# Two-layer GNN kernel: layer-0 dense steps interleaved with batched square roots, and the layer-1 bias product and w1 cuts rescheduled

A Trainium2 kernel in raw Bass, reviewed for correctness before it was run.

## The reference

~~~python
import numpy as np
import jax
import jax.numpy as jnp
def _softmax(x, axis=-1):
    return jax.nn.softmax(x, axis=axis)
def _gelu(x):
    return jax.nn.gelu(x, approximate=True)
def _silu(x):
    return jax.nn.silu(x)
def _sigmoid(x):
    return jax.nn.sigmoid(x)
def _layernorm(x, axis=-1, eps=1e-05):
    m = jnp.mean(x, axis=axis, keepdims=True)
    v = jnp.var(x, axis=axis, keepdims=True)
    return (x - m) / jnp.sqrt(v + eps)
def _scatter_add(tgt, idx, src, axis=0):
    return tgt.at[idx].add(src)
def _segment_sum(src, seg, n):
    return jax.ops.segment_sum(src, seg, n)
kernel_name = 'mk_gnn_preln_d2_gnn_r8_d3d61d'
def setup_inputs(seed: int=0):
    np.random.seed(seed)
    _w = jnp.asarray
    def _rec_inputs():
        import jax
        import jax.numpy as jnp
        _gk = jax.random.key(seed)
        x = 0.5 + 0.2886 * jax.random.normal(jax.random.fold_in(_gk, 1), (1250, 1024), jnp.float32)
        src = jax.random.randint(jax.random.fold_in(_gk, 2), (20000,), 0, 1250, jnp.int32)
        dst = jax.random.randint(jax.random.fold_in(_gk, 3), (20000,), 0, 1250, jnp.int32)
        _o = jnp.argsort(dst, stable=True)
        src = src[_o]
        dst = dst[_o]
        edge_weight = jax.random.uniform(jax.random.fold_in(_gk, 12), (20000,), jnp.float32, 0.0, 0.999998)
        return (x, src, dst, edge_weight)
    x, src, dst, edge_weight = _rec_inputs()
    def _L0_gnn_setup():
        import jax, jax.numpy as jnp
        import numpy as np
        N_NODES = 6250
        N_EDGES = 100000
        IN_SIZE = 1024
        EMB = 500
        key = jax.random.key(seed)
        ks = jax.random.split(key, 9)
        x = jax.random.uniform(ks[0], (N_NODES, IN_SIZE), dtype=jnp.float32)
        edge_index = jax.random.randint(ks[1], (2, N_EDGES), 0, N_NODES, dtype=jnp.int32)
        edge_weight = jax.random.uniform(ks[2], (N_EDGES,), dtype=jnp.float32)
        s = 0.05
        wenc = jax.random.normal(ks[3], (EMB, IN_SIZE), dtype=jnp.float32) * s
        benc = jax.random.normal(ks[4], (EMB,), dtype=jnp.float32) * s
        wdec = jax.random.normal(ks[5], (IN_SIZE, EMB), dtype=jnp.float32) * s
        bdec = jax.random.normal(ks[6], (IN_SIZE,), dtype=jnp.float32) * s
        conv_weight = jax.random.normal(ks[7], (EMB, EMB), dtype=jnp.float32) * 0.1
        lin_weight = jax.random.normal(ks[8], (EMB, EMB), dtype=jnp.float32) * 0.1 + jnp.eye(EMB, dtype=jnp.float32)
        return {'x': x, 'edge_index': edge_index, 'edge_weight': edge_weight, 'wenc': wenc, 'benc': benc, 'wdec': wdec, 'bdec': bdec, 'conv_weight': conv_weight, 'lin_weight': lin_weight}
    _L0_gnn_all = _L0_gnn_setup()
    _L0_gnn_in = {k: v for k, v in _L0_gnn_all.items() if k in ('wenc', 'benc', 'wdec', 'bdec', 'conv_weight', 'lin_weight')}
    del _L0_gnn_all
    def _L1_gnn_setup():
        import jax, jax.numpy as jnp
        import numpy as np
        N = 2500
        E = 40000
        D_IN = 1024
        D_OUT = 1024
        key = jax.random.key(seed)
        k1, k2, k3, k4 = jax.random.split(key, 4)
        x = jax.random.normal(k1, (N, D_IN), dtype=jnp.float32)
        edge_index = jax.random.randint(k2, (2, E), 0, N, dtype=jnp.int64)
        W = jax.random.normal(k3, (D_OUT, D_IN), dtype=jnp.float32) * (1.0 / np.sqrt(D_IN))
        b = jax.random.normal(k4, (D_OUT,), dtype=jnp.float32) * 0.01
        return {'x': x, 'edge_index': edge_index, 'W': W, 'b': b}
    _L1_gnn_all = _L1_gnn_setup()
    _L1_gnn_in = {k: v for k, v in _L1_gnn_all.items() if k in ('W', 'b')}
    del _L1_gnn_all
    return {'x': x, 'src': src, 'dst': dst, 'edge_weight': edge_weight, 'L0_gnn_wenc': _L0_gnn_in['wenc'], 'L0_gnn_benc': _L0_gnn_in['benc'], 'L0_gnn_wdec': _L0_gnn_in['wdec'], 'L0_gnn_bdec': _L0_gnn_in['bdec'], 'L0_gnn_conv_weight': _L0_gnn_in['conv_weight'], 'L0_gnn_lin_weight': _L0_gnn_in['lin_weight'], 'L1_gnn_W': _L1_gnn_in['W'], 'L1_gnn_b': _L1_gnn_in['b']}
def reference(x, src, dst, edge_weight, L0_gnn_wenc, L0_gnn_benc, L0_gnn_wdec, L0_gnn_bdec, L0_gnn_conv_weight, L0_gnn_lin_weight, L1_gnn_W, L1_gnn_b):
    import jax
    import jax.numpy as jnp
    def _L0_gnn_ref(x, edge_index, edge_weight, wenc, benc, wdec, bdec, conv_weight, lin_weight):
        import jax, jax.numpy as jnp
        import numpy as np
        N_NODES = 6250
        N_EDGES = 100000
        IN_SIZE = 1024
        EMB = 500
        h = jax.nn.sigmoid(x @ wenc.T + benc)
        h2 = h @ conv_weight
        src, dst = (edge_index[0], edge_index[1])
        msgs = h2[src] * edge_weight[:, None]
        agg = jax.ops.segment_sum(msgs, dst, num_segments=x.shape[0])
        hout = agg + h @ lin_weight.T
        p = hout @ wdec.T + bdec
        return p
    def _L1_gnn_ref(x, edge_index, W, b):
        import jax, jax.numpy as jnp
        import numpy as np
        N = 2500
        E = 40000
        D_IN = 1024
        D_OUT = 1024
        num_nodes = x.shape[0]
        self_idx = jnp.arange(num_nodes, dtype=edge_index.dtype)
        ei = jnp.concatenate([edge_index, jnp.stack([self_idx, self_idx], axis=0)], axis=1)
        row, col = (ei[0], ei[1])
        h = jnp.einsum('nd,od->no', x, W) + b
        deg = jnp.zeros((num_nodes,), dtype=h.dtype).at[row].add(1.0)
        deg_inv_sqrt = deg ** (-0.5)
        norm = deg_inv_sqrt[row] * deg_inv_sqrt[col]
        msg = norm[:, None] * h[col]
        out = jax.ops.segment_sum(msg, row, num_segments=num_nodes)
        return out
    edge_index = jnp.stack([src, dst])
    h = jnp.maximum(_layernorm(x, axis=-1), 0.0)
    x = x + _L0_gnn_ref(h, edge_index, edge_weight, L0_gnn_wenc, L0_gnn_benc, L0_gnn_wdec, L0_gnn_bdec, L0_gnn_conv_weight, L0_gnn_lin_weight)
    h = jnp.maximum(_layernorm(x, axis=-1), 0.0)
    x = x + _L1_gnn_ref(h, edge_index, L1_gnn_W, L1_gnn_b)
    return x
_drawn_inputs = setup_inputs
def setup_inputs(seed=0):
    import zlib
    import numpy as np
    out = dict(_drawn_inputs(seed))
    spreads = {}
    factors = {'L0_gnn_benc': 2.943, 'L0_gnn_bdec': 8.0, 'L1_gnn_b': 64.0}
    for name, (base, spread) in spreads.items():
        noise = np.random.default_rng([zlib.crc32(name.encode()), seed]).standard_normal(out[name].shape)
        drawn = base * np.exp(spread * noise) if base else spread * noise
        out[name] = jnp.asarray(drawn.astype(out[name].dtype))
    for name, factor in factors.items():
        out[name] = (out[name] * factor).astype(out[name].dtype)
    return out
~~~

## The kernel before

This version passed the check below.

Parts that the change does not touch are left out, as marked.

~~~python
from contextlib import ExitStack
import concourse.bass as bass
from concourse import mybir
ALU = mybir.AluOpType
ACT = mybir.ActivationFunctionType
AX = mybir.AxisListType.X
F32 = mybir.dt.float32
F32R = mybir.dt.float32r
F16 = mybir.dt.float16
BF16 = mybir.dt.bfloat16
I32 = mybir.dt.int32
U32 = mybir.dt.uint32
NODES, D, F, EDGES = 1250, 1024, 500, 20000
P = 125
T = NODES // P
KD = D // 128
KF = F // P
W = 25
NW = NODES // W
WC = W * T
WT = P // W
B = 2 * P
NB = NODES // B
BW = B // W
ALIGN = 32
SLOTS = 4
ROW = SLOTS * 128
HC = EDGES // ALIGN // P
CH = EDGES // P
RING = 8
UNITS = 13
STG = 4
XBANKS = 6
AFTER = 3
LATE = 2
XRING = 3
FIRST = 4
ZRING = 9
HSCALE = 1024.0
MAGIC = 12582912.0
EPS = 1e-5
KEY, SLO, WHI, WLO = range(4)
def schedule():
    def turns(b):
        return [("norm", 2 * b), ("norm", 2 * b + 1)] + [("t", b, q) for q in range(KD // 2)]
    def encoder(b):
        return [("e", b, f) for f in range(KF)]
    steps = [("stats", 0), ("stats", 1), ("edges",), ("hot", 0), ("hot", 1)]
    dense = turns(0) + [("cut", "we", k) for k in range(KD)] + encoder(0)
    dense += [("stats", t) for t in range(2, 6)] + turns(1) + turns(2) + encoder(1)
    dense += [("stats", t) for t in range(6, T)] + turns(3) + encoder(2) + turns(4) + encoder(3)
    dense += [("cut", "wc", k) for k in range(KF)] + encoder(4)
    dense += [("load", "wl")]
    dense += [("g", t) for t in range(T - AFTER)]
    cost = {"stats": 1.2, "norm": 0.5, "cut": 0.6, "t": 0.6, "e": 2.5, "g": 3.0, "load": 0.0}
    total, spent, w = sum(cost[s[0]] for s in dense), 0.0, 0
    for s in dense + [("end",)]:
        while w < NW and (w * total <= spent * NW or s[0] == "end"):
            steps += [("win", w)] + [("hot", w + 2)] * (w + 2 < NW)
            w += 1
        if s[0] != "end":
            steps += [s]
            spent += cost[s[0]]
    steps += [("general",)]
    steps += [("raw", 0)]
    for i in range(AFTER):
        steps += [("cut", "wl", k) for k in range(KF) if k * AFTER // KF == i]
        steps += [("g", T - AFTER + i)]
    for n in range(NB):
        if n:
            steps += [("raw", n)]
        steps += [("unit", n, k) for k in range(T)] + [("s", n)]
        if n < 2:
            steps += [("degrees",), ("large",)][n:n + 1]
    steps += [("counts", 0)]
    steps += [("cut", "wd", k) for k in range(KF // 2)]
    steps += [("c", 0, q) for q in range(3)]
    steps += [("cut", "wd", k) for k in range(KF // 2, KF)]
    for t in range(T):
        steps += [("p", t), ("stats1", t)]
        k = t + 1 if t + 1 < T - LATE else T - LATE if t == T - 1 else None
        if k is not None:
            steps += [("counts", k)] + [("c", k, q) for q in range(3)]
        steps += [("norm1", t)]
        if t:
            steps += [("h1lo", t - 1)]
    for k in range(T - LATE + 1, T):
        steps += [("counts", k)] + [("c", k, q) for q in range(3)]
    steps += [("h1lo", T - 1), ("load", "w1")]
    steps += [("flag",), ("bias",)]
    for b in range(NB):
        for k in range(1 if b else 0, KD):
            if b == 0 and k >= KD // 2:
                steps += [("cut", "w1", k - KD // 2)]
            steps += [("z", b, k)]
        if b == 0:
            steps += [("cut", "w1", k) for k in range(KD // 2, KD)]
        if b + 1 < NB:
            steps += [("z", b + 1, 0)]
        steps += [("o", 2 * b + j) for j in range(2)]
    return steps
def build(nc, x, rows_src, rows_dst, rows_w, heads_dst, nat_src, nat_dst, nat_w,
          wenc, benc, wdec, bdec, wconv, wlin, w1, b1, out):
    adj = nc.dram_tensor("adj_scratch", (P, NW, 2 * WC), F32).ap()
    x1d = nc.dram_tensor("x1_scratch", (NODES, D), F32).ap()
    x_t = x.rearrange("(t p) d -> p t d", p=P)
    x1_t = x1d.rearrange("(t p) d -> p t d", p=P)
    out_t = out.rearrange("(t p) d -> p t d", p=P)
    STEPS = schedule()
    banks_of = {}
    accs, his, n_bank = {}, {}, 0
    for s in STEPS:
        if s[0] in "tegspczo" or s[0] in ("bias",):
            names = {"s": [(*s, f) for f in range(KF)] if s[0] == "s" else None,
                     "p": [(*s, i) for i in range(2)], "o": [(*s, i) for i in range(2)]}.get(s[0]) or [s]
            for g in names:
                accs[g] = len(accs)
                banks_of[g] = accs[g] % XBANKS
                if s[0] in "tgscz":
                    his[g] = len(his)
    cuts = {s: i for i, s in enumerate([s for s in STEPS if s[0] == "cut"])}
    with ExitStack() as ctx:
        base = (nc.sbuf_base + 31) // 32 * 32
        def at(name, shape, dt, off):
            assert base + off <= nc.sbuf_usable_end
            return nc.alloc_sbuf_tensor_at(name, shape, dt, offset=base + off)
        def sem(name):
            return ctx.enter_context(nc.semaphore(name))
        top = [0]
        def small(name, shape, dt):
# ... lines 131 to 133 left out
            off = top[0]
            top[0] += (n * (2 if dt in (F16, BF16) else 4) + 31) // 32 * 32
            return at(name, shape, dt, off)
        ident = small("ident", [128, 128], F32)
        lane = small("lane", [128, 128], F32)
# ... lines 139 to 142 left out
        benc_c = small("benc_c", [P, KF], F32)
        stats = small("stats", [P, 2, 2, 6], F32)
        mv = small("mv", [P, T, 2], F32)
        std = small("std", [P, T], F32)
        rstd = small("rstd", [P, T], F32)
        nbias = small("nbias", [P, T], F32)
# ... lines 149 to 156 left out
        degmax = small("degmax", [P, 1], F32)
        flag = small("flag", [1, 1], I32)
        epsc = small("epsc", [P, 1], F32)
        iota128 = small("iota128", [128, 128], F16)
        iota250 = small("iota250", [128, WC], F16)
# ... lines 162 to 168 left out
        CST = 20480
        assert top[0] <= CST, top[0]
        R1, R2, R3, R4, R5, R6, R7 = CST, 61440, 93440, 125440, 165440, 181440, 201920
        KEEP = 209920
        h0 = at("h0", [P, T, D], F32, R1)
        we = [at(f"we{i}", [128, KD, F], F32R, R2 + 16000 * i) for i in range(2)]
        h0T = [[at(f"h0T{b}{i}", [128, KD, B], F32R, R3 + 16000 * b + 8000 * i) for i in range(2)] for b in range(2)]
        hT = [at(f"hT{i}", [P, KF, NODES], F32R, R4 + 20000 * i) for i in range(2)]
        wc = [at(f"wc{i}", [P, KF, F], F32R, R5 + 8000 * i) for i in range(2)]
        sig = at("sig", [P, 2, B], F32, KEEP)
        ei = [at(f"ei{i}", [NW, ROW], I32, R4 + 2048 * i) for i in range(2)]
# ... lines 180 to 201 left out
        oW = R1 + 25024
        w1s = [at("w1_hi", [128, KD, D], F32R, oW), at("w1_lo", [128, KD, D], F32R, oW + 32768)]
        xo = at("xo", [P, 2, D], F32, oW + 65536)
        z = [at(f"z{i}", [128, ZRING, B], F32R, R5 + (4 * B * ZRING + 31) // 32 * 32 * i) for i in range(2)]
        bt = at("bt", [P, D], F32, R5 + 20000 + 20480)
        cut_of = {
            "we": (at("we_raw", [128, KD, F], F32, R2 + 16000), we),
            "wc": (at("wc_raw", [P, KF, F], F32, R5 + 8000), wc),
            "wl": (at("wl_raw", [P, KF, F], F32, R2 + 8000), wl),
            "wd": (at("wd_raw", [P, KF, D], F32, R1 + 40320), wd),
            "w1": (at("w1_raw", [128, KD, D], F32, oW + 32768), w1s),
        }
        assert oW + 65536 + 8192 <= R5 - 25024 - 20480 and R1 + 25024 + 12288 <= R1 + 40320
        bank = [ctx.enter_context(nc.psum_tensor(f"bank{i}", [128, 512], F32)) for i in range(8)]
        wbank = bank[XBANKS:]
        GEN_STEPS = 7
# ... lines 218 to 221 left out
        x_in = [sem(f"x_in{t}") for t in range(T)]
        cut_in = {n: sem(f"{n}_in") for n in ("we", "wc", "wl", "wd", "w1_first", "w1_second")}
        raw_in = [sem(f"raw_in{i}") for i in range(2)]
        craw_in = [sem(f"craw_in{i}") for i in range(2)]
# ... lines 226 to 250 left out
        cut_hi = sem("cut_hi")
        cut_ready = {n: sem(f"{n}_ready") for n in ("we", "wc", "wl", "wd", "w1")}
        sig_ready = sem("sig_ready")
        hT_hi_ready = sem("hT_hi_ready")
        mv_ready = sem("mv_ready")
        std_ready = sem("std_ready")
        deg_sums = sem("deg_sums")
        dsq_ready = sem("dsq_ready")
# ... lines 259 to 268 left out
        flag_acc = sem("flag_acc")
        flag_ready = sem("flag_ready")
        cb_ready = sem("cb_ready")
        bt_ready = sem("bt_ready")
        xo_ready = sem("xo_ready")
        gen_in = sem("gen_in")
        gen_fields = sem("gen_fields")
        gen_pair = sem("gen_pair")
        gen_used = sem("gen_used")
        gen_stage = sem("gen_stage")
        gen_out = sem("gen_out")
        gen_deg = sem("gen_deg")
        block = ctx.enter_context(nc.Block())
        def acc_done(eng, g):
            eng.wait_ge(acc_ready, accs[g] + 1)
        def hi_done(eng, g):
            eng.wait_ge(hi_ready, his[g] + 1)
        def read_done(eng, g):
            eng.wait_ge(bank_free, accs[g] + 1)
        def cut_done(eng, name, k):
            eng.wait_ge(cut_ready[name], k + 1)
        def cut_lo(eng, ops, s):
            raw_w, parts = cut_of[s[1]]
            eng.wait_ge(cut_hi, cuts[s] + 1)
            ops.tensor_tensor(parts[1][:, s[2], :], raw_w[:, s[2], :], parts[0][:, s[2], :].bitcast(F32),
                              ALU.subtract).then_inc(cut_ready[s[1]], 1)
        def loaded(eng, name, k):
            if name == "w1":
                name = "w1_first" if k < KD // 2 else "w1_second"
            eng.wait_ge(cut_in[name], 16)
        def z_free(eng, b, k):
            i = b * KD + k - ZRING
            if i >= 0:
                acc_done(eng, ("o", 2 * (i // KD) + 1, 1))
        def unit_free(eng, u):
            n, k = divmod(u, T)
            if k == T - 1:
                acc_done(eng, ("s", n, KF - 1))
            else:
                eng.wait_ge(unit_used, n * (T - 1) + k + 1)
        @block.sync
        def _(sp):
            sp.dma_start(heads_i[:], heads_dst).then_inc(heads_in, 16)
            for t in range(T):
                sp.dma_start(h0[:, t, :], x_t[:, t, :]).then_inc(x_in[t], 16)
                if t == 1:
                    sp.wait_ge(rows_in, 48)
                    sp.dma_start(cut_of["we"][0][:], wenc.rearrange("(k p) f -> p k f", p=128)).then_inc(cut_in["we"], 16)
            sp.dma_start(benc_c[:], benc).then_inc(small_in, 16)
            sp.dma_start(bd_bc[:], bdec.broadcast_to([P, D])).then_inc(small_in, 16)
            sp.dma_start(b1_bc[:], b1.broadcast_to([P, D])).then_inc(small_in, 16)
            sp.dma_start(cut_of["wc"][0][:], wconv.rearrange("(k p) f -> p k f", p=P)).then_inc(cut_in["wc"], 16)
            def load_raw(n):
                if n >= 2:
                    sp.wait_ge(unit_ready, T * (n - 1))
                sp.dma_start(raw[:, n % 2, :, :, :].rearrange("p w d s -> p w (d s)"),
                             adj[:, BW * n:BW * (n + 1), WC:2 * WC]).then_inc(raw_in[n % 2], 16)
            def load_x(t):
                if t >= XRING:
                    sp.wait_ge(h1_ready, t - XRING + 1)
                sp.dma_start(x1[:, t % XRING, :], x_t[:, t, :]).then_inc(xb_in[t % XRING], 16)
            def load_counts(k):
                if k >= 2:
                    acc_done(sp, ("c", k - 2, 2))
                sp.dma_start(craw[k % 2][:].rearrange("p w d s -> p w (d s)"),
                             adj[:, WT * k:WT * (k + 1), 0:WC]).then_inc(craw_in[k % 2], 16)
            for s in STEPS:
                if s[0] == "win":
                    w = s[1]
                    sp.wait_ge(stage_ready, w + 1)
                    sp.dma_start(adj[:, w, :], stage[:, w % STG, :]).then_inc(stage_out[w % STG], 16)
                elif s[0] == "general":
                    for i in range(STG):
                        sp.wait_ge(stage_out[i], 16 * len(range(i, NW, STG)))
                    sp.wait_ge(missed_ready, 1)
                    m = sp.value_load(missed[0:1, 0:1], min_val=0, max_val=1)
                    with sp.If(m != 0):
                        acc_done(sp, ("e", NB - 1, KF - 1))
                        for i, a in enumerate((nat_src, nat_dst)):
                            sp.dma_start(gen_i[i][:], a).then_inc(gen_in, 16)
                        sp.dma_start(gen[0][:], nat_w).then_inc(gen_in, 16)
                        sp.wait_ge(gen_out, 16 * NW)
                        sp.wait_ge(gen_deg, NW + 1)
                    sp.wait_ge(deg_sum, NW)
                elif s == ("load", "wl"):
                    acc_done(sp, ("e", NB - 1, KF - 1))
                    sp.dma_start(cut_of["wl"][0][:], wlin.rearrange("(k p) f -> p k f", p=P)).then_inc(cut_in["wl"], 16)
                elif s == ("load", "w1"):
                    acc_done(sp, ("p", T - 1, 1))
                    for h, name in enumerate(("w1_first", "w1_second")):
                        ks = slice(KD // 2 * h, KD // 2 * (h + 1))
                        sp.dma_start(cut_of["w1"][0][:, ks, :],
                                     w1.rearrange("(k p) f -> p k f", p=128)[:, ks, :]).then_inc(cut_in[name], 16)
                elif s[0] == "raw":
                    if s[1] == 0:
                        load_raw(0)
                    if s[1] + 1 < NB:
                        load_raw(s[1] + 1)
                elif s[0] == "s" and s[1] == NB - 1:
                    sp.wait_ge(unit_used, (NB - 1) * (T - 1) + 1)
                    sp.dma_start(cut_of["wd"][0][:], wdec.rearrange("(k p) f -> p k f", p=P)).then_inc(cut_in["wd"], 16)
                    load_counts(0)
                    acc_done(sp, ("s", NB - 1, KF - 1))
                    load_x(0)
                    load_counts(1)
                    load_x(1)
                    load_x(2)
                elif s[0] == "p":
                    t = s[1]
                    read_done(sp, ("p", t, 1))
                    sp.dma_start(x1_t[:, t, :], x1[:, t % XRING, :]).then_inc(x1_out[t % XRING], 16)
                elif s[0] == "h1lo":
                    if s[1] + XRING < T:
                        load_x(s[1] + XRING)
                elif s[0] == "c" and s[2] == 2 and s[1] + 2 < T:
                    load_counts(s[1] + 2)
                elif s[0] == "o":
                    t = s[1]
                    if t == 0:
                        for i in range(XRING):
                            sp.wait_ge(x1_out[i], 16 * len(range(i, T, XRING)))
                        sp.wait_ge(h1_ready, T)
                    if t >= 2:
                        sp.wait_ge(out_done[t % 2], 16 * (t // 2))
                    sp.dma_start(xo[:, t % 2, :], x1_t[:, t, :]).then_inc(xo_in[t % 2], 16)
                    if t >= 1:
                        read_done(sp, ("o", t - 1, 1))
                        sp.dma_start(out_t[:, t - 1, :], xo[:, (t - 1) % 2, :]).then_inc(out_done[(t - 1) % 2], 16)
            read_done(sp, ("o", T - 1, 1))
            sp.dma_start(out_t[:, T - 1, :], xo[:, (T - 1) % 2, :]).then_inc(out_done[(T - 1) % 2], 16)
            for i in range(2):
                sp.wait_ge(out_done[i], 16 * (T // 2))
        @block.gpsimd
        def _(pool):
# ... lines 403 to 410 left out
            iota(iota250[:], [[1, WC]], 0, 0)
            nc.gpsimd.memset(epsc[:], EPS).then_inc(iotas, 1)
            nc.gpsimd.memset(ones[:], 1.0).then_inc(iotas, 1)
            nc.gpsimd.memset(dacc[:], 0.0).then_inc(iotas, 1)
# ... lines 415 to 417 left out
            pool.wait_ge(iotas, 9)
            for s in STEPS:
                if s[0] == "cut" and s[1] in ("we", "wc", "wl"):
                    cut_lo(pool, nc.gpsimd, s)
                if s[0] == "e":
# ... lines 423 to 448 left out
                    pool.wait_ge(small_in, 48)
                    pool.wait_ge(xb_in[t % XRING], 16 * (t // XRING + 1))
                    nc.gpsimd.tensor_tensor(x1[:, t % XRING, :], x1[:, t % XRING, :], bd_bc[:], ALU.add).then_inc(xb_ready, 1)
                elif s[0] == "counts":
                    k = s[1]
                    pool.wait_ge(craw_in[k % 2], 16 * (k // 2 + 1))
                    diag = craw[k % 2][:, :, :, k].rearrange("p w d -> p (w d)")
                    nc.gpsimd.tensor_tensor(diag, diag, ident[0:P, 0:P], ALU.add).then_inc(diag_ready, 1)
                elif s[0] == "o":
                    t = s[1]
                    pool.wait_ge(xo_in[t % 2], 16 * (t // 2 + 1))
                    pool.wait_ge(bt_ready, t + 1)
                    nc.gpsimd.tensor_tensor(xo[:, t % 2, :], xo[:, t % 2, :], bt[:], ALU.add).then_inc(xo_ready, 1)
        @block.scalar
        def _(act):
            for s in STEPS:
                if s[0] == "norm":
                    t = s[1]
                    act.wait_ge(rstd_ready, t + 1)
                    nc.scalar.activation(h0[:, t, :], h0[:, t, :], ACT.Relu, bias=nbias[:, t:t + 1],
                                         scale=rstd[:, t:t + 1]).then_inc(relu_ready, 1)
                elif s[0] in ("stats", "stats1"):
                    t = s[1]
                    act.wait_ge(iotas, 9)
                    act.wait_ge(mv_ready, T * (s[0] == "stats1") + t + 1)
                    nc.scalar.activation(std[:, t:t + 1], mv[:, t, 1:2], ACT.Sqrt, bias=epsc[:]).then_inc(std_ready, 1)
                elif s[0] == "degrees":
                    act.wait_ge(deg_sums, 1)
                    nc.scalar.activation(dsq[:], deg[:], ACT.Sqrt).then_inc(dsq_ready, 1)
                elif s[0] == "cut":
                    raw_w, parts = cut_of[s[1]]
                    loaded(act, s[1], s[2])
                    if s[1:] == ("w1", 0):
                        acc_done(act, ("c", T - 1, 2))
                        act.wait_ge(h1_ready, T)
                    if s[1:] == ("wd", 0):
                        acc_done(act, ("s", NB - 1, KF - 1))
                    nc.scalar.copy(parts[0][:, s[2], :], raw_w[:, s[2], :]).then_inc(cut_hi, 1)
                elif s[0] == "t":
                    b, q = s[1:]
                    if b >= 2:
                        acc_done(act, ("e", b - 2, KF - 1))
                    acc_done(act, s)
                    nc.scalar.copy(h0T[b % 2][0][:, 2 * q:2 * q + 2, :],
                                   bank[banks_of[s]][:, 0:2 * B].rearrange("p (k n) -> p k n", k=2)).then_inc(hi_ready, 1)
                elif s[0] == "e":
                    b, f = s[1:]
# ... lines 496 to 498 left out
                    if b * KF + f >= 2:
                        read_done(act, ("e", *divmod(b * KF + f - 2, KF)))
                    ps = bank[banks_of[s]][0:P, 0:B]
                    nc.scalar.activation(sig[:, i, :], ps, ACT.Sigmoid, bias=benc_c[:, f:f + 1]).then_inc(sig_ready, 1)
                elif s[0] == "g":
                    t = s[1]
                    acc_done(act, s)
                    if t == 0:
                        acc_done(act, ("t", NB - 1, KD // 2 - 1))
                    nc.scalar.copy(g_[0][:, t, :], bank[banks_of[s]][0:P, 0:F]).then_inc(hi_ready, 1)
                elif s[0] == "hot":
                    w = s[1]
                    for j in range(SLOTS):
# ... lines 512 to 525 left out
                elif s[0] == "general":
                    act.wait_ge(missed_ready, 1)
                    m = act.value_load(missed[0:1, 0:1], min_val=0, max_val=1)
                    with act.If(m != 0):
                        act.wait_ge(stage_out[0], 16 * len(range(0, NW, STG)))
                        act.wait_ge(deg_sum, NW)
                        with act.Fori(0, NW) as w:
# ... lines 533 to 539 left out
                elif s[0] == "unit":
# ... lines 541 to 545 left out
                    if u == 0:
                        acc_done(act, ("e", NB - 1, KF - 1))
                    nc.scalar.copy(units[0][:, u % UNITS, :],
                                   raw[:, n % 2, :, :, k].rearrange("p w d -> p (w d)")).then_inc(unit_hi, 1)
# ... lines 550 to 555 left out
                elif s[0] == "norm1":
                    t = s[1]
                    act.wait_ge(rstd_ready, T + t + 1)
                    tile = x1[:, t % XRING, :]
                    nc.scalar.activation(h1[0][:, t, :], tile, ACT.Relu, bias=nbias[:, t:t + 1],
                                         scale=rstd[:, t:t + 1]).then_inc(h1_hi_ready, 1)
                    act.wait_ge(h1_hi_ready, t + 1)
                    act.wait_ge(x1_out[t % XRING], 16 * (t // XRING + 1))
                    nc.scalar.activation(tile, tile, ACT.Relu, bias=nbias[:, t:t + 1],
                                         scale=rstd[:, t:t + 1]).then_inc(relu_ready, 1)
                elif s[0] == "c":
# ... lines 567 to 570 left out
                elif s[0] == "z":
                    b, k = s[1:]
                    acc_done(act, s)
                    z_free(act, b, k)
                    nc.scalar.copy(z[0][:, (b * KD + k) % ZRING, :], bank[banks_of[s]][:, 0:B]).then_inc(hi_ready, 1)
                elif s[0] == "o":
                    t = s[1]
# ... lines 578 to 580 left out
                    nc.scalar.activation(bt[:], b1_bc[:], ACT.Copy, scale=cb[:, t:t + 1]).then_inc(bt_ready, 1)
        @block.vector
        def _(dve):
            chain = [0]
            v = nc.vector
            def link(ins):
                chain[0] += 1
                ins.then_inc(vec, 1)
                dve.wait_ge(vec, chain[0])
            def divide(o, tmp, a, n):
                link(v.tensor_scalar(tmp, a, 1.0 / n, -(n - 1) / (2.0 * n), ALU.mult, ALU.add))
                link(v.tensor_scalar(o, tmp, MAGIC, MAGIC, ALU.add, ALU.subtract))
            def statistics(t, src, n):
                for i in range(2):
                    if n > 1 and i == 0:
                        dve.wait_ge(mv_ready, n - 1)
                    ins = v.bn_stats(stats[:, t % 2, i, :], src[:, 512 * i:512 * (i + 1)])
                link(ins)
                v.bn_aggr(mv[:, t, :], stats[:, t % 2, :, :].rearrange("p a b -> p (a b)")).then_inc(mv_ready, 1)
            def norm(t, scaled):
                dve.wait_ge(mv_ready, T * scaled + t + 1)
                dve.wait_ge(std_ready, T * scaled + t + 1)
                r, m = rstd[:, t:t + 1], nbias[:, t:t + 1]
                link(v.reciprocal(r, std[:, t:t + 1]))
                if scaled:
                    link(v.tensor_tensor(r, r, dis_s[:, t:t + 1], ALU.mult))
                v.scalar_tensor_tensor(m, mv[:, t, 0:1], -1.0, r, ALU.mult, ALU.mult).then_inc(rstd_ready, 1)
            dve.wait_ge(iotas, 9)
            link(v.tensor_scalar(ident[:], lane[:], pcol[:], None, ALU.is_equal))
            dve.wait_ge(heads_in, 16)
            link(v.tensor_copy(heads[:], heads_i[:]))
            v.tensor_tensor(before[:], heads[:].unsqueeze(2).broadcast_to([P, HC, NW]),
                            firsts[:].unsqueeze(1).broadcast_to([P, HC, NW]), ALU.is_lt).then_inc(before_ready, 1)
            dve.wait_ge(starts_acc, 1)
            link(v.tensor_scalar(start_f[:], bank[1][0:NW, 0:1], -1.0, 0.0, ALU.add, ALU.max))
            v.tensor_copy(start[:], start_f[:]).then_inc(starts_ready, 1)
            for s in STEPS:
                if s[0] == "stats":
                    dve.wait_ge(x_in[s[1]], 16)
                    statistics(s[1], h0[:, s[1], :], s[1])
                elif s[0] == "norm":
                    norm(s[1], 0)
                elif s[0] == "cut":
                    if s[1] in ("wd", "w1"):
                        cut_lo(dve, v, s)
                elif s[0] == "edges":
                    dve.wait_ge(rows_in, 48)
                    sf, df, a, b, wt = er[1][:], er[2][:], er[3][:], er[4][:], er[0][:]
# ... lines 629 to 649 left out
                    dve.wait_ge(cols_ready, 1)
                elif s[0] == "hot":
                    w = s[1]
                    for j in range(SLOTS):
# ... lines 654 to 740 left out
                elif s[0] == "large":
                    dve.wait_ge(flag_acc, 1)
                    v.tensor_scalar(flag[:], bank[6][0:1, 0:1], 0.0, None, ALU.is_gt).then_inc(flag_ready, 1)
                elif s[0] == "p":
                    t = s[1]
                    dve.wait_ge(xb_ready, t + 1)
                    for i in range(2):
                        g = ("p", t, i)
                        acc_done(dve, g)
                        ins = v.tensor_tensor(x1[:, t % XRING, 512 * i:512 * (i + 1)], bank[banks_of[g]][0:P, :],
                                              x1[:, t % XRING, 512 * i:512 * (i + 1)], ALU.add).then_inc(bank_free, 1)
                elif s[0] == "stats1":
                    read_done(dve, ("p", s[1], 1))
                    statistics(s[1], x1[:, s[1] % XRING, :], T + s[1])
                elif s[0] == "norm1":
                    norm(s[1], 1)
                elif s[0] == "h1lo":
                    t = s[1]
                    dve.wait_ge(relu_ready, T + t + 1)
                    v.tensor_tensor(h1[1][:, t, :], x1[:, t % XRING, :], h1[0][:, t, :], ALU.subtract).then_inc(h1_ready, 1)
                elif s[0] == "c":
# ... lines 762 to 764 left out
                    v.tensor_tensor(a2[1][:, k, c0:c1], bank[banks_of[s]][0:P, 0:c1 - c0], a2[0][:, k, c0:c1],
                                    ALU.subtract).then_inc(bank_free, 1)
                elif s[0] == "bias":
                    acc_done(dve, s)
                    pc = bank[banks_of[s]][0:P, 0:2 * T].rearrange("p (t i) -> p t i", i=2)
                    v.tensor_reduce(csum[:], pc, AX, ALU.add).then_inc(bank_free, 1)
                    read_done(dve, s)
                    v.tensor_tensor(cb[:], csum[:], dis_u[:], ALU.mult).then_inc(cb_ready, 1)
                elif s[0] == "z":
                    b, k = s[1:]
                    hi_done(dve, s)
                    slot = (b * KD + k) % ZRING
                    v.tensor_tensor(z[1][:, slot, :], bank[banks_of[s]][:, 0:B], z[0][:, slot, :].bitcast(F32),
                                    ALU.subtract).then_inc(bank_free, 1)
                elif s[0] == "o":
                    t = s[1]
                    dve.wait_ge(xo_ready, t + 1)
                    for i in range(2):
                        g = ("o", t, i)
                        acc_done(dve, g)
                        xs = xo[:, t % 2, 512 * i:512 * (i + 1)]
                        v.scalar_tensor_tensor(xs, bank[banks_of[g]][0:P, :], dis_u[:, t:t + 1], xs, ALU.mult,
                                               ALU.add).then_inc(bank_free, 1)
        @block.tensor
        def _(pe):
            def take(g):
                if accs[g] >= XBANKS:
                    pe.wait_ge(bank_free, accs[g] - XBANKS + 1)
                return bank[banks_of[g]]
            def product(o, lhs, rhs, first, last):
                pe.matmul(o, lhs[0], rhs[0], start=first, stop=False, skip_group_check=True)
                pe.matmul(o, lhs[0], rhs[1], start=False, stop=False, skip_group_check=True)
                return pe.matmul(o, lhs[1], rhs[0], start=False, stop=last, skip_group_check=True)
            def layer1_z(o, b, f, tiles, parts):
                for k in tiles:
                    pe.wait_ge(h1_ready, k + 1)
                    for part in parts:
                        for i in range(2):
                            ins = pe.matmul(o, h1[i][:, k, 128 * f:128 * (f + 1)], a2[part][:, k, B * b:B * (b + 1)],
                                            start=(k == 0 and part == 0 and i == 0),
                                            stop=(k == T - 1 and part == parts[-1] and i == 1),
                                            skip_group_check=True)
                return ins
            def layer1(parts):
                for s in STEPS[STEPS.index(("flag",)) + 1:]:
                    if s[0] == "bias":
                        o = take(s)
                        pe.wait_ge(dis_ready, 1)
                        for k in range(T):
                            read_done(pe, ("c", k, 2))
                            for t in range(T):
                                for part in parts:
                                    ins = pe.matmul(o[0:P, 2 * t:2 * t + 2], a2[part][:, k, P * t:P * (t + 1)],
                                                    dis16[:, k, :], start=(k == 0 and t == 0 and part == 0),
                                                    stop=(k == T - 1 and part == parts[-1]), skip_group_check=True)
                        ins.then_inc(acc_ready, 1)
                    elif s[0] == "z":
                        b, f = s[1:]
                        if b == 0 and f < FIRST:
                            if f == 0:
                                banks = [take(("z", 0, i)) for i in range(FIRST)]
                                for i in range(FIRST):
                                    layer1_z(banks[i][:, 0:B], 0, i, range(T - 1), parts)
                            ins = layer1_z(banks[f][:, 0:B], 0, f, [T - 1], parts)
                        else:
                            ins = layer1_z(take(s)[:, 0:B], b, f, range(T), parts)
                        ins.then_inc(acc_ready, 1)
                    elif s[0] == "o":
                        t = s[1]
                        for i in range(2):
                            g = ("o", t, i)
                            o = take(g)[0:P, :]
                            read_done(pe, ("z", t // 2, KD - 1))
                            c = P * (t % 2)
                            for k in range(KD):
                                cut_done(pe, "w1", k)
                                slot = (t // 2 * KD + k) % ZRING
                                ins = product(o, [z[j][:, slot, c:c + P] for j in range(2)],
                                              [w1s[j][:, k, 512 * i:512 * (i + 1)] for j in range(2)], k == 0, k == KD - 1)
                            ins.then_inc(acc_ready, 1)
            pe.wait_ge(before_ready, 1)
            for c in range(HC):
                ins = pe.matmul(bank[1][0:NW, 0:1], before[:, c, :], ones[0:P, 0:1], start=(c == 0), stop=(c == HC - 1))
            ins.then_inc(starts_acc, 1)
            for s in STEPS:
                if s[0] == "edges":
                    pe.wait_ge(fields_ready, 1)
                    for i in range(4):
# ... lines 853 to 885 left out
                elif s[0] == "e":
                    b, f = s[1:]
                    o = take(s)[0:P, 0:B]
                    read_done(pe, ("t", b, KD // 2 - 1))
                    for k in range(KD):
                        cut_done(pe, "we", k)
                        ins = product(o, [we[i][:, k, P * f:P * (f + 1)] for i in range(2)],
                                      [h0T[b % 2][i][:, k, :] for i in range(2)], k == 0, k == KD - 1)
                    ins.then_inc(acc_ready, 1)
                elif s[0] == "g":
                    t = s[1]
                    o = take(s)[0:P, 0:F]
                    read_done(pe, ("e", t // 2, KF - 1))
                    for k in range(KF):
                        cut_done(pe, "wc", k)
                        ins = product(o, [hT[i][:, k, P * t:P * (t + 1)] for i in range(2)],
                                      [wc[i][:, k, :] for i in range(2)], k == 0, k == KF - 1)
                    ins.then_inc(acc_ready, 1)
                elif s[0] == "general":
# ... lines 905 to 920 left out
                elif s[0] == "s":
                    n = s[1]
                    o = []
                    for f in range(KF):
                        o.append(take(("s", n, f))[0:P, 0:B])
                        for k in range(KF):
                            cut_done(pe, "wl", k)
                            product(o[f], [wl[i][:, k, P * f:P * (f + 1)] for i in range(2)],
                                    [hT[i][:, k, B * n:B * (n + 1)] for i in range(2)], k == 0, False)
                    read_done(pe, ("g", T - 1))
                    for k in range(T):
                        u = n * T + k
# ... lines 933 to 971 left out
def kernel(**inputs):
# ... lines 973 to 992 left out
    args = [nc.dram_tensor(n, v.shape, mybir.dt.from_np(v.dtype), kind="ExternalInput").ap() for n, v in arrays.items()]
    out = nc.dram_tensor("out", (NODES, D), F32, kind="ExternalOutput").ap()
# ... lines 995 to 998 left out
~~~

## The change

The change rebuilds the layer-0 step list so that transposes, normalisations, weight cuts and statistics sit beside encoder products through `mix`, which keeps the tensor engine fed. The square roots for layer 0 become three batched `roots` steps, so ScalarE switches less often between its square-root table and the others. The `we` load moves behind two more input tiles. In layer 1 the bias product moves behind the first block of `z`, the `w1` cuts are spread over the later `z` steps, and `layer1_z` itself waits for each adjacency tile.

~~~diff
--- before.py
+++ after.py
@@ -40,20 +40,28 @@
 MAGIC = 12582912.0
 EPS = 1e-5
 KEY, SLO, WHI, WLO = range(4)
 def schedule():
-    def turns(b):
-        return [("norm", 2 * b), ("norm", 2 * b + 1)] + [("t", b, q) for q in range(KD // 2)]
-    def encoder(b):
-        return [("e", b, f) for f in range(KF)]
-    steps = [("stats", 0), ("stats", 1), ("edges",), ("hot", 0), ("hot", 1)]
-    dense = turns(0) + [("cut", "we", k) for k in range(KD)] + encoder(0)
-    dense += [("stats", t) for t in range(2, 6)] + turns(1) + turns(2) + encoder(1)
-    dense += [("stats", t) for t in range(6, T)] + turns(3) + encoder(2) + turns(4) + encoder(3)
-    dense += [("cut", "wc", k) for k in range(KF)] + encoder(4)
+    def turn(b):
+        return [("t", b, q) for q in range(KD // 2)]
+    def mix(*lists):
+        return [s for _, _, s in sorted(((j + 0.5) / len(l), i, s) for i, l in enumerate(lists) for j, s in enumerate(l))]
+    steps = [("stats", 0), ("stats", 1), ("roots", 0, 2), ("edges",), ("hot", 0), ("hot", 1)]
+    dense = [("norm", 0), ("norm", 1)] + turn(0) + [("stats", 2), ("stats", 3), ("roots", 2, 4), ("norm", 2), ("norm", 3)]
+    dense += mix([("cut", "we", k) for k in range(KD)], turn(1))
+    dense += mix([("e", 0, f) for f in range(KF)], [("stats", t) for t in range(4, T)])
+    dense += [("roots", 4, T), ("norm", 4), ("norm", 5)]
+    for b in range(1, NB):
+        if b == 1:
+            dense += turn(2)
+        if b + 1 < NB:
+            beside = [("norm", 2 * b + 2), ("norm", 2 * b + 3)] + turn(b + 1)
+        else:
+            beside = [("cut", "wc", k) for k in range(KF)]
+        dense += mix([("e", b, f) for f in range(KF)], beside)
     dense += [("load", "wl")]
     dense += [("g", t) for t in range(T - AFTER)]
-    cost = {"stats": 1.2, "norm": 0.5, "cut": 0.6, "t": 0.6, "e": 2.5, "g": 3.0, "load": 0.0}
+    cost = {"stats": 1.2, "roots": 0.0, "norm": 0.5, "cut": 1.0, "t": 0.6, "e": 2.5, "g": 3.0, "load": 0.0}
     total, spent, w = sum(cost[s[0]] for s in dense), 0.0, 0
     for s in dense + [("end",)]:
         while w < NW and (w * total <= spent * NW or s[0] == "end"):
             steps += [("win", w)] + [("hot", w + 2)] * (w + 2 < NW)
@@ -76,9 +84,9 @@
     steps += [("cut", "wd", k) for k in range(KF // 2)]
     steps += [("c", 0, q) for q in range(3)]
     steps += [("cut", "wd", k) for k in range(KF // 2, KF)]
     for t in range(T):
-        steps += [("p", t), ("stats1", t)]
+        steps += [("p", t), ("stats1", t), ("roots1", t, t + 1)]
         k = t + 1 if t + 1 < T - LATE else T - LATE if t == T - 1 else None
         if k is not None:
             steps += [("counts", k)] + [("c", k, q) for q in range(3)]
         steps += [("norm1", t)]
@@ -86,16 +94,16 @@
             steps += [("h1lo", t - 1)]
     for k in range(T - LATE + 1, T):
         steps += [("counts", k)] + [("c", k, q) for q in range(3)]
     steps += [("h1lo", T - 1), ("load", "w1")]
-    steps += [("flag",), ("bias",)]
+    steps += [("flag",)]
     for b in range(NB):
         for k in range(1 if b else 0, KD):
-            if b == 0 and k >= KD // 2:
-                steps += [("cut", "w1", k - KD // 2)]
+            if b == 0 and k >= FIRST:
+                steps += [("cut", "w1", 2 * (k - FIRST)), ("cut", "w1", 2 * (k - FIRST) + 1)]
             steps += [("z", b, k)]
         if b == 0:
-            steps += [("cut", "w1", k) for k in range(KD // 2, KD)]
+            steps += [("bias",)]
         if b + 1 < NB:
             steps += [("z", b + 1, 0)]
         steps += [("o", 2 * b + j) for j in range(2)]
     return steps
@@ -286,8 +294,10 @@
         def read_done(eng, g):
             eng.wait_ge(bank_free, accs[g] + 1)
         def cut_done(eng, name, k):
             eng.wait_ge(cut_ready[name], k + 1)
+        roots = {(i, t): n + 1 for n, (i, t0, t1) in enumerate(
+            [(int(s[0] == "roots1"), *s[1:]) for s in STEPS if s[0] in ("roots", "roots1")]) for t in range(t0, t1)}
         def cut_lo(eng, ops, s):
             raw_w, parts = cut_of[s[1]]
             eng.wait_ge(cut_hi, cuts[s] + 1)
             ops.tensor_tensor(parts[1][:, s[2], :], raw_w[:, s[2], :], parts[0][:, s[2], :].bitcast(F32),
@@ -312,8 +322,9 @@
             for t in range(T):
                 sp.dma_start(h0[:, t, :], x_t[:, t, :]).then_inc(x_in[t], 16)
                 if t == 1:
                     sp.wait_ge(rows_in, 48)
+                if t == 3:
                     sp.dma_start(cut_of["we"][0][:], wenc.rearrange("(k p) f -> p k f", p=128)).then_inc(cut_in["we"], 16)
             sp.dma_start(benc_c[:], benc).then_inc(small_in, 16)
             sp.dma_start(bd_bc[:], bdec.broadcast_to([P, D])).then_inc(small_in, 16)
             sp.dma_start(b1_bc[:], b1.broadcast_to([P, D])).then_inc(small_in, 16)
@@ -466,13 +477,13 @@
                     t = s[1]
                     act.wait_ge(rstd_ready, t + 1)
                     nc.scalar.activation(h0[:, t, :], h0[:, t, :], ACT.Relu, bias=nbias[:, t:t + 1],
                                          scale=rstd[:, t:t + 1]).then_inc(relu_ready, 1)
-                elif s[0] in ("stats", "stats1"):
-                    t = s[1]
+                elif s[0] in ("roots", "roots1"):
+                    t0, t1 = s[1:]
                     act.wait_ge(iotas, 9)
-                    act.wait_ge(mv_ready, T * (s[0] == "stats1") + t + 1)
-                    nc.scalar.activation(std[:, t:t + 1], mv[:, t, 1:2], ACT.Sqrt, bias=epsc[:]).then_inc(std_ready, 1)
+                    act.wait_ge(mv_ready, T * (s[0] == "roots1") + t1)
+                    nc.scalar.activation(std[:, t0:t1], mv[:, t0:t1, 1], ACT.Sqrt, bias=epsc[:]).then_inc(std_ready, 1)
                 elif s[0] == "degrees":
                     act.wait_ge(deg_sums, 1)
                     nc.scalar.activation(dsq[:], deg[:], ACT.Sqrt).then_inc(dsq_ready, 1)
                 elif s[0] == "cut":
@@ -598,9 +609,9 @@
                 link(ins)
                 v.bn_aggr(mv[:, t, :], stats[:, t % 2, :, :].rearrange("p a b -> p (a b)")).then_inc(mv_ready, 1)
             def norm(t, scaled):
                 dve.wait_ge(mv_ready, T * scaled + t + 1)
-                dve.wait_ge(std_ready, T * scaled + t + 1)
+                dve.wait_ge(std_ready, roots[scaled, t])
                 r, m = rstd[:, t:t + 1], nbias[:, t:t + 1]
                 link(v.reciprocal(r, std[:, t:t + 1]))
                 if scaled:
                     link(v.tensor_tensor(r, r, dis_s[:, t:t + 1], ALU.mult))
@@ -797,8 +808,9 @@
                 return pe.matmul(o, lhs[1], rhs[0], start=False, stop=last, skip_group_check=True)
             def layer1_z(o, b, f, tiles, parts):
                 for k in tiles:
                     pe.wait_ge(h1_ready, k + 1)
+                    read_done(pe, ("c", k, 2))
                     for part in parts:
                         for i in range(2):
                             ins = pe.matmul(o, h1[i][:, k, 128 * f:128 * (f + 1)], a2[part][:, k, B * b:B * (b + 1)],
                                             start=(k == 0 and part == 0 and i == 0),
@@ -810,9 +822,8 @@
                     if s[0] == "bias":
                         o = take(s)
                         pe.wait_ge(dis_ready, 1)
                         for k in range(T):
-                            read_done(pe, ("c", k, 2))
                             for t in range(T):
                                 for part in parts:
                                     ins = pe.matmul(o[0:P, 2 * t:2 * t + 2], a2[part][:, k, P * t:P * (t + 1)],
                                                     dis16[:, k, :], start=(k == 0 and t == 0 and part == 0),
@@ -823,10 +834,10 @@
                         if b == 0 and f < FIRST:
                             if f == 0:
                                 banks = [take(("z", 0, i)) for i in range(FIRST)]
                                 for i in range(FIRST):
-                                    layer1_z(banks[i][:, 0:B], 0, i, range(T - 1), parts)
-                            ins = layer1_z(banks[f][:, 0:B], 0, f, [T - 1], parts)
+                                    layer1_z(banks[i][:, 0:B], 0, i, range(T - LATE), parts)
+                            ins = layer1_z(banks[f][:, 0:B], 0, f, range(T - LATE, T), parts)
                         else:
                             ins = layer1_z(take(s)[:, 0:B], b, f, range(T), parts)
                         ins.then_inc(acc_ready, 1)
                     elif s[0] == "o":
~~~

## The check

The check is the build for the chip, then a run in the instruction-level simulator with its race detector on. The run must end, and the outputs must be finite and agree with the reference within bounds. The ways it can end:

A. it passes
B. a data race: two accesses to the same memory (SBUF, PSUM or DRAM) that nothing orders, a PSUM bank conflict among them
C. a semaphore race: a wait that different increments can meet, or an increment or clear that is not ordered with a wait and can change what the wait sees
D. deadlock or hang: instructions wait on each other for ever, whether the build finds the cycle, the simulator stops, or the run times out
E. NaN or inf turns up in an output or on the way
F. wrong values: finite, but they differ from the reference by more than the check allows
G. a read of memory that was never written or still holds another tile's data, or an access out of bounds
H. the build refuses the kernel: no space, an operand or instruction that the hardware rules do not allow, or a check of the builder such as low-precision accumulation
I. the chip stops the program with an error

## The review, before the run

**Step list, expanded by hand (least trust).** After `encoder` 0 the list gets `[("roots", 4, T), ("norm", 4), ("norm", 5)]`. In the loop, b = 1 then adds `turn(2)` through `if b == 1`. The same trip builds `beside = [("norm", 2 * b + 2), ("norm", 2 * b + 3)] + turn(b + 1)`, which for b = 1 is norm 4, norm 5 and `turn(2)` again. For b = 2 and 3 it gives norms 6 to 9 and turns 3 and 4, once each. So `("norm", 4)`, `("norm", 5)` and all four `("t", 2, q)` appear twice in `STEPS`.

**Effect on group numbers.** `accs[g] = len(accs)` assumes each key is new. On a repeat it overwrites the old number and the dict does not grow.
- t(0,·) gets 0–3, t(1,·) 4–7, e(0,·) 8–11, and the first t(2,·) 12–15.
- `mix` orders the b = 1 part as norm4, e10, norm5, e11, t20, t21, e12, t22, e13, t23.
- e10 = 16 and e11 = 17. t20 is renumbered to 18 and t21 also to 18, then e12 = 18. t22 and e13 are both 19, and t23 and e20 are both 20.
- `his` for all four t(2,q) becomes 12, the same as t(3,0).

The engines are traced after the dict is complete, so the first occurrence of t(2,0) also uses 18.

**What the machine does there.** Only 12 numbered groups precede the first t(2,0), so `bank_free` and `acc_ready` can reach at most 12.
- TensorE calls `take`, whose `pe.wait_ge(bank_free, accs[g] - XBANKS + 1)` asks for 18 − 6 + 1 = 13. The thirteenth increment can only come from t(2,0) itself or from something later on TensorE. The PE "t" branch is not shown, but every numbered group takes its bank this way.
- ScalarE, at the same step, runs `acc_done(act, s)` and waits for `acc_ready` ≥ 19, against 12.
- VectorE's half of that step is not shown. It would wait through `hi_done` for `hi_ready` ≥ 13, with 8 available.
- The sync engine stops at its next `stage_ready` wait.

Nothing can release the cycle. If it were somehow passed, norm 4 and norm 5 would apply scale, bias and Relu twice in place on `h0`, and pairs of groups would share a bank.

**Before that point, found safe.**
- `std_ready`: the three layer-0 `roots` steps count 1, 2, 3 and `roots1` counts 4 to 13. `roots[scaled, t]` names exactly those values.
- `mv`: ScalarE waits `mv_ready` ≥ `T * (s[0] == "roots1") + t1`, so every tile in `mv[:, t0:t1, 1]` has been written. The input and `std[:, t0:t1]` have the same shape.
- `std` reuse: the layer-1 write follows `rstd_ready`, which follows the linked reciprocal.
- `stats` ring: the wait on `mv_ready` ≥ n − 1 still covers the two slots.
- `h0T[1]`: turn 1 now precedes encoder 0, but it is a separate buffer from `h0T[0]`, and `read_done(pe, ("t", b, KD // 2 - 1))` still guards each encoder.
- Banks: t(1,·) needs `bank_free` up to 2 and e(0,3) needs 6. Both are reachable.
- `we`: the later DMA is still covered by `cut_in["we"]`. `cost` has an entry for every step kind used, including `roots`.

**After that point.**
- The bias move keeps `accs` in step order, and ScalarE's `o` step still follows `cb_ready`.
- The new `read_done(pe, ("c", k, 2))` in `layer1_z` replaces the ordering that the bias step used to give.
- All eight `w1` cuts are issued across z(0,4) to z(0,7), in order.

No new unordered access appears before the stall, so a race report ahead of it is unlikely.

Chances: A 1%, B 2%, C 1%, D 92%, E 0.5%, F 2%, G 0.5%, H 0.5%, I 0.5%.

Forecast: D

## The result

The version deadlocked.

~~~text
DeadlockException: Deadlock detected!
simulate(): machine quiescent with 18 timeline(s) still parked — deadlock:
  core 0 I-1072: parked on SemWait { wait: SyncWait { sync_type: semaphore, id: 155, ant_name: Some("acc_ready"), wait_mode: sem_ge_imm, wait_value: Some(19), wait_reg: None }, receive_overhead_ns: 8 }
  core 0 I-1074: parked on DeviceAcquire { device: Engine { engine: Activation, component: WAIT_STAGE }, role: OTHER, parts: DeviceParts { mask: 65535, mode: 0 } }
  core 0 I-203: parked on SemWait { wait: SyncWait { sync_type: semaphore, id: 151, ant_name: Some("stage_ready"), wait_mode: sem_ge_imm, wait_value: Some(17), wait_reg: None }, receive_overhead_ns: 0 }
  core 0 I-2614: parked on SemWait { wait: SyncWait { sync_type: semaphore, id: 156, ant_name: Some("hi_ready"), wait_mode: sem_ge_imm, wait_value: Some(13), wait_reg: None }, receive_overhead_ns: 7 }
  core 0 I-2616: parked on DeviceAcquire { device: Engine { engine: DVE, component: WAIT_STAGE }, role: OTHER, parts: DeviceParts { mask: 65535, mode: 0 } }
  core 0 I-2618: parked on DeviceAcquire { device: Engine { engine: DVE, component: WAIT_STAGE }, role: OTHER, parts: DeviceParts { mask: 65535, mode: 0 } }
  core 0 I-2620: parked on DeviceAcquire { device: Engine { engine: DVE, component: WAIT_STAGE }, role: OTHER, parts: DeviceParts { mask: 65535, mode: 0 } }
  core 0 I-2622: parked on DeviceAcquire { device: Engine { engine: DVE, component: WAIT_STAGE }, role: OTHER, parts: DeviceParts { mask: 65535, mode: 0 } }
  core 0 I-2624: parked on DeviceAcquire { device: Engine { engine: DVE, component: WAIT_STAGE }, role: OTHER, parts: DeviceParts { mask: 65535, mode: 0 } }
  core 0 I-2625: parked on DeviceAcquire { device: Engine { engine: DVE, component: WAIT_STAGE }, role: OTHER, parts: DeviceParts { mask: 65535, mode: 0 } }
  core 0 I-2626: parked on DeviceAcquire { device: Engine { engine: DVE, component: WAIT_STAGE }, role: OTHER, parts: DeviceParts { mask: 65535, mode: 0 } }
  core 0 I-2627: parked on DeviceAcquire { device: Engine { engine: DVE, component: WAIT_STAGE }, role: OTHER, parts: DeviceParts { mask: 65535, mode: 0 } }
  core 0 I-2632: parked on DeviceAcquire { device: Engine { engine: DVE, component: ISSUE_QUEUE }, role: OTHER, parts: DeviceParts { mask: 65535, mode: 0 } }
  core 0 I-4369: parked on SemWait { wait: SyncWait { sync_type: semaphore, id: 157, ant_name: Some("bank_free"), wait_mode: sem_ge_imm, wait_value: Some(13), wait_reg: None }, receive_overhead_ns: 12 }
  core 0 I-505: parked on Sem
~~~

## The repair

A later version passed the same check. Against the failing version:

~~~diff
--- before.py
+++ after.py
@@ -45,22 +45,20 @@
         return [("t", b, q) for q in range(KD // 2)]
     def mix(*lists):
         return [s for _, _, s in sorted(((j + 0.5) / len(l), i, s) for i, l in enumerate(lists) for j, s in enumerate(l))]
     steps = [("stats", 0), ("stats", 1), ("roots", 0, 2), ("edges",), ("hot", 0), ("hot", 1)]
     dense = [("norm", 0), ("norm", 1)] + turn(0) + [("stats", 2), ("stats", 3), ("roots", 2, 4), ("norm", 2), ("norm", 3)]
     dense += mix([("cut", "we", k) for k in range(KD)], turn(1))
     dense += mix([("e", 0, f) for f in range(KF)], [("stats", t) for t in range(4, T)])
     dense += [("roots", 4, T), ("norm", 4), ("norm", 5)]
     for b in range(1, NB):
-        if b == 1:
-            dense += turn(2)
         if b + 1 < NB:
-            beside = [("norm", 2 * b + 2), ("norm", 2 * b + 3)] + turn(b + 1)
+            beside = [("norm", t) for t in (2 * b + 4, 2 * b + 5) if t < T] + turn(b + 1)
         else:
             beside = [("cut", "wc", k) for k in range(KF)]
         dense += mix([("e", b, f) for f in range(KF)], beside)
     dense += [("load", "wl")]
     dense += [("g", t) for t in range(T - AFTER)]
     cost = {"stats": 1.2, "roots": 0.0, "norm": 0.5, "cut": 1.0, "t": 0.6, "e": 2.5, "g": 3.0, "load": 0.0}
     total, spent, w = sum(cost[s[0]] for s in dense), 0.0, 0
     for s in dense + [("end",)]:
         while w < NW and (w * total <= spent * NW or s[0] == "end"):
~~~

## Why

**The fault.** The new `schedule()` puts the third block's transposes into the step list twice. The first copy is

`if b == 1:` / `dense += turn(2)`

The second comes in the same trip from

`beside = [("norm", 2 * b + 2), ("norm", 2 * b + 3)] + turn(b + 1)`

With b = 1 that line gives norm 4, norm 5 and `turn(2)`. Norms 4 and 5 were already placed before the loop.

**The numbering.** `accs[g] = len(accs)` needs every key to be new. A repeated key is overwritten and the dict does not grow.
- t(0,·) take 0–3, t(1,·) 4–7, e(0,·) 8–11 and the first t(2,·) 12–15.
- The `mix` for b = 1 then gives e(1,0) = 16 and e(1,1) = 17.
- Next, t(2,0) is renumbered to 18, t(2,1) to 18, and e(1,2) takes 18.
- `his` falls the same way: all four t(2,q) end at 12.

Numbers 12–15 now belong to no group. The engine programs read the finished dict, so the first t(2,0) already carries 18 and 12.

**The order of events.** Twelve groups come before the first t(2,0) in code order. That leaves at most 12 in `acc_ready` and `bank_free`, and 8 in `hi_ready`.

TensorE reaches its bank wait for t(2,0) and asks for 18 − 6 + 1 = 13. The thirteenth increment of `bank_free` comes only after t(2,0) has been produced and read, so it lies behind this wait. ScalarE, at the same step, waits in `acc_done(act, s)` for 19. VectorE waits for `hi_ready` ≥ 13. These are the three values in the tool's message. After the overwrite no group holds 12, so `bank_free` 13 cannot be a `read_done`. Other groups share 18, but t(2,0) is first in code order.

The fourth value fits the first copy too. The costs in `dense` sum to 113.0, and 35.4 is spent before the first t(2,0). Since 15 × 113 = 1695 ≤ 35.4 × 50 = 1770 < 16 × 113 = 1808, windows 0–15 stand before it. Window 16 falls after t(2,1). The sync engine is parked on `stage_ready` ≥ 17, which is window 16.

**The repair.** Deleting `if b == 1: dense += turn(2)` makes every key of `accs` unique. Recounted, t(2,0) becomes 14 and needs `bank_free` ≥ 9, with 12 groups ahead of it in the transposes of blocks 0 and 1 and the encoder of block 0, plus e(1,0) and e(1,1). No wait or check was loosened, so this is a cure.

The other edit moves the norms two tiles ahead, `for t in (2 * b + 4, 2 * b + 5) if t < T`. It removes the second norm 4 and norm 5. Those repeats do not cause this hang, because their waits can be met. They would apply scale, bias and Relu again in place on `h0` (not run). The guard `t < T` drops tiles 10 and 11 at b = 3.

The `roots` batching, the later `we` load, the bias move, the `w1` cuts and the new `read_done` in `layer1_z` are untouched by the repair and pass in it, so they do not cause the stall by themselves.

**Not settled.** The "t" branches of TensorE and VectorE are left out above; their waits are inferred from `take`, `hi_done` and the tool's values. The tool's list is cut off in the entry for I-505, so what GpSimd waits for is not shown. What a version with the deadlock removed but the doubled norms kept would give was not run.

## On a chip

The kernel would hang on a chip as well: the waits are plain semaphore thresholds in the program, and every instruction that would raise the counts far enough stands behind a wait that is not met. The Trainium skill's page "Debugging Trainium Hangs" lists an unsatisfiable set of semaphore waits as a cause of a kernel hang, which ends in an execution timeout; no run on a chip is shown.

## The review in hindsight

The review named the cause and the letter. The step that decided it was expanding the list for b = 1 and seeing `turn(2)` twice, then noting that `accs[g] = len(accs)` overwrites a repeated key, and that "The engines are traced after the dict is complete, so the first occurrence of t(2,0) also uses 18." That turned a doubled step into three numeric waits, 13, 19 and 13, all of which the tool printed. The remark that the sync engine stops at its next `stage_ready` wait was also borne out.

One small slip: "pairs of groups would share a bank" understates it. By the review's own count, number 18 belongs to three groups: t(2,0), t(2,1) and e(1,2). The forecast does not depend on it.

## What to carry to other kernels

When a change rewrites a generated step list, expand it by hand for each loop trip and check that every step key occurs exactly once, above all where a special first trip is added to a general one. If semaphore thresholds or bank numbers are derived from the list through `d[key] = len(d)`, a repeated key renumbers its first occurrence, and the next key to be numbered gets the same number. Compare the resulting threshold with the number of increments that stand before the wait in code order.
